# A change to a kernel

A Trainium2 kernel in raw Bass. Each change is traced through the code before it is run; then its result is given, and at the end why.

## The inputs

From the reference program:

~~~python
kernel_name = 'mk_dlrm_tower_d1_rec_r8_0ac960'
~~~

The reference program's inputs, by name, type and shape:

~~~text
dense_ctx: float32 [512, 16]
ids: int32 [512, 39]
tbl_0: float32 [125000, 16]
tbl_1: float32 [1250, 16]
tbl_2: float32 [12500, 16]
tbl_3: float32 [1000, 16]
tbl_4: float32 [1250, 16]
tbl_5: float32 [1250, 16]
tbl_6: float32 [1000, 16]
tbl_7: float32 [1000, 16]
tbl_8: float32 [12500, 16]
tbl_9: float32 [1000, 16]
tbl_10: float32 [12500, 16]
tbl_11: float32 [12500, 16]
tbl_12: float32 [125000, 16]
tbl_13: float32 [12500, 16]
tbl_14: float32 [1250, 16]
tbl_15: float32 [125000, 16]
tbl_16: float32 [12500, 16]
tbl_17: float32 [1000, 16]
tbl_18: float32 [12500, 16]
tbl_19: float32 [125000, 16]
tbl_20: float32 [1000, 16]
tbl_21: float32 [12500, 16]
tbl_22: float32 [12500, 16]
tbl_23: float32 [1250, 16]
tbl_24: float32 [125000, 16]
tbl_25: float32 [12500, 16]
tbl_26: float32 [1000, 16]
tbl_27: float32 [1000, 16]
tbl_28: float32 [12500, 16]
tbl_29: float32 [1250, 16]
tbl_30: float32 [1250, 16]
tbl_31: float32 [125000, 16]
tbl_32: float32 [1000, 16]
tbl_33: float32 [125000, 16]
tbl_34: float32 [12500, 16]
tbl_35: float32 [125000, 16]
tbl_36: float32 [1250, 16]
tbl_37: float32 [1000, 16]
tbl_38: float32 [125000, 16]
W_top1: float32 [272, 512]
b_top1: float32 [512]
W_top2: float32 [512, 256]
b_top2: float32 [256]
W_top3: float32 [256, 1]
L0_rec_w0: float32 [39, 39, 128]
L0_rec_w1: float32 [39, 64, 128]
L0_rec_w2: float32 [39, 64, 128]
L0_rec_b0: float32 [128]
L0_rec_b1: float32 [128]
L0_rec_b2: float32 [128]
~~~

## The kernel

This version passes the check below.

~~~python
import concourse.bass as bass
from concourse import mybir
from contextlib import ExitStack
BATCH, FIELDS, DIM = 512, 39, 16
PART = 128
OUT = 128
KEEP = OUT // 2
SUB = 32
N = DIM * SUB
CHUNKS = BATCH // SUB
BY = PART // SUB
GATHERS = -(-FIELDS // BY)
ROT = FIELDS // 2 + 1
ROT_PER_TILE = PART // FIELDS
T0 = -(-ROT // ROT_PER_TILE)
TURN = FIELDS + 1
ROWS0 = ROT_PER_TILE * TURN
LAST0 = (ROT - (T0 - 1) * ROT_PER_TILE) * TURN
T1 = -(-FIELDS // 2)
SKEW = 11
LAST = T1 - 1
TIMES = 5
LINES = TIMES * FIELDS
GT = 2
G0 = -(-T0 // GT)
G1 = T1 // GT
SPLIT = {0: (1,), 1: (2, 4, 6, 8), 2: (2, 5, 8)}
GROUPS = {0: G0, 1: G1, 2: G1}
WHOLE_SLOTS = 4
RAW_SLOTS = 2
PART_SLOTS = 4
LAG = 2
SECTION = 4
SECTIONS = T1 // SECTION
STORES = 2 * BY
FOLDS = 3
FIRST_ROWS, FIRST_KEPT = 11, 2
H1, H2, DENSE = 512, 256, 16
DENSE_AT = (0, 32, 64)
DENSE_ROWS = DENSE_AT[-1] + DENSE
def tiles_of(layer, g):
    return range(GT * g, min(T0 if layer == 0 else T1 - 1, GT * g + GT))
def whole_tiles(layer):
    return [t for g in range(GROUPS[layer]) if g not in SPLIT[layer] for t in tiles_of(layer, g)]
def split_tiles(layer):
    return [t for g in SPLIT[layer] for t in tiles_of(layer, g)]
def tower(nc, A, fields, out):
    fp32, fp32r, i32 = mybir.dt.float32, mybir.dt.float32r, mybir.dt.int32
    ALU, ACT = mybir.AluOpType, mybir.ActivationFunctionType
    RELU = ACT.Relu
    with ExitStack() as ctx:
        def sb(name, shape, dt=fp32):
            return ctx.enter_context(nc.sbuf_tensor(name, shape, dt))
        def bank(name):
            return ctx.enter_context(nc.psum_tensor(name, [PART, N], fp32))
        def sem(name):
            return ctx.enter_context(nc.semaphore(name))
        W = {n: len(whole_tiles(n)) for n in range(3)}
        P0, P1, P2 = (len(split_tiles(n)) for n in range(3))
        PARTS = P0 + P1 + P2 + 2
        w = [sb(f"w{n}", [PART, W[n], OUT]) for n in range(3)]
        w_high = sb("w_high", [PART, PARTS, OUT], fp32r)
        w_low = sb("w_low", [PART, PARTS, OUT], fp32r)
        wt3 = sb("wt3", [PART, H2 // PART])
        bias = sb("bias", [PART, 3])
        bt1 = sb("bt1", [PART, H1 // PART])
        bt2 = sb("bt2", [PART, H2 // PART])
        ident = sb("ident", [PART, PART])
        ids_all = sb("ids_all", [PART, CHUNKS, GATHERS], i32)
        base = sb("base", [PART, GATHERS], i32)
        rows_all = sb("rows_all", [PART, CHUNKS, GATHERS], i32)
        emb = [sb(f"emb{n}", [PART, GATHERS * DIM]) for n in range(2)]
        xt = sb("xt", [PART, 2, PART])
        rot = sb("rot", [PART, T0, N])
        rep = sb("rep", [ROWS0, N])
        bc = [sb(f"bc{n}", [PART, T1, N]) for n in range(2)]
        whole = sb("whole", [PART, WHOLE_SLOTS, GT, N])
        raw = sb("raw", [PART, RAW_SLOTS, GT, N])
        high = sb("high", [PART, PART_SLOTS, GT, N], fp32r)
        low = sb("low", [PART, PART_SLOTS, GT, N], fp32r)
        stack_raw = sb("stack_raw", [PART, N])
        stack = sb("stack", [PART, N], fp32r)
        direct = [sb("direct01", [PART, N]), sb("direct2", [PART, N])]
        halves = [sb(f"sum{n}", [PART, n * SUB]) for n in (8, 4, 2)]
        logits = sb("logits", [PART, 2, BATCH])
        dense = sb("dense", [PART, BATCH // PART, DENSE_ROWS])
        dense_parts = sb("dense_parts", [DENSE_ROWS, BATCH], fp32r)
        rows = bc[1][:, :, :].rearrange("p a n -> p (a n)").rearrange("p (t s) -> p t s", s=OUT)
        to_split = rows[:, 0:PARTS, :]
        w0_rev = rows[:, PARTS:PARTS + T0, :]
        wt1 = bc[0][:, 0:2, :]
        wt1_dense = bc[0][0:DENSE_ROWS, 2, :].rearrange("p (a s) -> p a s", s=OUT)
        wt1_parts = w_high[0:DENSE_ROWS, 0:H1 // OUT, :]
        wt2 = bc[0][:, 3:5, :].rearrange("p a (b n) -> p (a b) n", n=H2)
        h1 = whole[:, 0:2].rearrange("p a b n -> p (a b) n")
        h2 = whole[:, 2]
        y = whole[0:1, 3, 0]
        z = [bank(f"z{n}") for n in range(3)]
        xk = [bank(f"xk{n}") for n in range(2)]
        tp = bank("tp")
        top = [bank(f"top{n}") for n in range(2)]
        left0 = top[1][0:ROWS0, :]
        h1_banks = (top[0], top[1], tp, z[0])
        ids_in = sem("ids_in")
        w0_in = sem("w0_in")
        split_in = sem("split_in")
        w12_in = sem("w12_in")
        small_in = sem("small_in")
        small_top_in = sem("small_top_in")
        top_in = sem("top_in")
        ident_zero = sem("ident_zero")
        ident_ready = sem("ident_ready")
        w0_ready = sem("w0_ready")
        w_high_ready = sem("w_high_ready")
        w_low_ready = sem("w_low_ready")
        rows_ready = sem("rows_ready")
        gathered = [sem(f"gathered{n}") for n in range(2)]
        transposed = sem("transposed")
        xt_ready = sem("xt_ready")
        stored = sem("stored")
        rep_in = sem("rep_in")
        left_ready = sem("left_ready")
        rot_first = sem("rot_first")
        rot_rest = sem("rot_rest")
        bc_in = [[sem(f"bc_in{b}_{n}") for n in range(SECTIONS)] for b in range(2)]
        whole_ready = sem("whole_ready")
        whole_free = sem("whole_free")
        raw_ready = sem("raw_ready")
        high_ready = sem("high_ready")
        low_ready = sem("low_ready")
        parts_free = sem("parts_free")
        stack_ready = sem("stack_ready")
        stack_high = sem("stack_high")
        stack_low = sem("stack_low")
        stack_free = sem("stack_free")
        x_ready = [sem(f"x_ready{n}") for n in range(2)]
        d_ready = [sem(f"d_ready{n}") for n in range(3)]
        d_free = [sem(f"d_free{n}") for n in range(3)]
        folded = sem("folded")
        dense_zero = sem("dense_zero")
        dense_in = sem("dense_in")
        dense_t = sem("dense_t")
        dense_high = sem("dense_high")
        top_high = sem("top_high")
        top_parts = sem("top_parts")
        dense_ready = sem("dense_ready")
        h1_done = sem("h1_done")
        h1_ready = sem("h1_ready")
        h2_done = sem("h2_done")
        h2_ready = sem("h2_ready")
        y_done = sem("y_done")
        y_ready = sem("y_ready")
        written = sem("written")
        block = ctx.enter_context(nc.Block())
        CHUNK_ROWS = LINES * N
        ROWS = (ROWS0, PART, PART)
        PHASES = range(1, CHUNKS)
        IN = range(CHUNKS)
        STEPS = [(0, 0), (1, 0), (0, 1), (2, 0), (0, 2), (1, 1)]
        STEPS += [(layer, p + 2 - layer) for p in PHASES for layer in range(3) if p + 2 - layer in IN]
        EACH = [(layer, c, g) for layer, c in STEPS for g in range(GROUPS[layer])]
        WHOLE_NO = {x: n for n, x in enumerate(x for x in EACH if x[2] not in SPLIT[x[0]])}
        SPLIT_NO = {x: n for n, x in enumerate(x for x in EACH if x[2] in SPLIT[x[0]])}
        STACK_NO = {x: n for n, x in enumerate(x for x in STEPS if x[0])}
        FOLDED = [(0, 0), (1, 0), (0, 1), (0, 2), (1, 1)]
        FOLDED += [x for p in range(1, CHUNKS + 1) for x in ((2, p - 1), (0, p + 2), (1, p + 1)) if x[1] in IN]
        FOLD_NO = {x: n for n, x in enumerate(FOLDED)}
        PART_AT = {(layer, t): n for n, (layer, t) in enumerate((m, t) for m in range(3) for t in split_tiles(m))}
        WHOLE_AT = {(m, t): n for m in range(3) for n, t in enumerate(whole_tiles(m))}
        def wholes_to(layer, c, g):
            return max(WHOLE_NO[layer, c, h] for h in range(g + 1) if h not in SPLIT[layer]) + 1
        def splits_to(layer, c, g):
            return max(SPLIT_NO[layer, c, h] for h in range(g + 1) if h in SPLIT[layer]) + 1
        def layer0_read(engine, c):
            engine.wait_ge(whole_ready, wholes_to(0, c, G0 - 1))
            engine.wait_ge(raw_ready, splits_to(0, c, G0 - 1))
        def store_rows(queue, c, part):
            at, turns, again = c * CHUNK_ROWS, GATHERS * N, FIELDS * N
            first, width = (0, PART) if part == 0 else (PART // DIM, (GATHERS - PART // DIM) * DIM)
            for f in range(BY):
                if part and f == BY - 1:
                    width = (FIELDS - f * GATHERS - first) * DIM
                queue.dma_start(bass.AP(fields.tensor, at + f * turns + first * N, [[SUB, width], [again, TIMES], [1, SUB]]),
                                xt[0:width, part, None, f * SUB:(f + 1) * SUB].to_broadcast([width, TIMES, SUB])).then_inc(stored, 16)
        @block.sync
        def _(sp):
            sp.dma_start(ids_all[:, :, :], A["ids"]).then_inc(ids_in, 16)
            sp.dma_start(w[0][0:ROWS0, :, :], A["w0_whole"].rearrange("(t p) s -> p t s", p=ROWS0)).then_inc(w0_in, 16)
            sp.dma_start(to_split[0:ROWS0, 0:P0, :], A["w0_split"].rearrange("(t p) s -> p t s", p=ROWS0)).then_inc(w0_in, 16)
            sp.dma_start(w0_rev[0:ROWS0, :, :], A["w0_rev"].rearrange("(t p) s -> p t s", p=ROWS0)).then_inc(w0_in, 16)
            sp.dma_start(to_split[:, P0:PARTS, :], A["w12_split"].rearrange("(t p) s -> p t s", p=PART)).then_inc(split_in, 16)
            for layer in (1, 2):
                sp.dma_start(w[layer][:, :, :], A[f"w{layer}_whole"].rearrange("(t p) s -> p t s", p=PART)).then_inc(w12_in, 16)
            def store(c):
                sp.wait_ge(xt_ready, 2 * (c + 1))
                store_rows(sp, c, 0)
                if c:
                    store_rows(sp, c, 1)
                sp.wait_ge(stored, (c + 1) * 16 * STORES)
            def load_rotations(c):
                at = c * CHUNK_ROWS
                if c > 1:
                    sp.wait_ge(left_ready, c - 1)
                elif c:
                    layer0_read(sp, 0)
                for r in range(ROT_PER_TILE):
                    src = bass.AP(fields.tensor, at, [[N, TURN], [1, N]])
                    sp.dma_start(rep[r * TURN:(r + 1) * TURN, :], src).then_inc(rep_in, 16)
                if c > 1:
                    layer0_read(sp, c - 1)
                for first, last, arrived in ((0, GT, rot_first), (GT, T0, rot_rest)):
                    src = bass.AP(fields.tensor, at + first * ROT_PER_TILE * N, [[N, PART], [ROT_PER_TILE * N, last - first], [1, N]])
                    sp.dma_start(rot[:, first:last, :], src).then_inc(arrived, 16)
            def load_broadcasts(c, sections=range(SECTIONS)):
                at, b = c * CHUNK_ROWS, c % 2
                if c == 1:
                    sp.wait_ge(w0_ready, 2)
                    sp.wait_ge(w_high_ready, 2)
                    sp.wait_ge(w_low_ready, 2)
                for n in sections:
                    first, end = SECTION * n, min(LAST, SECTION * (n + 1))
                    if c >= 2:
                        g = (end - 1) // GT
                        sp.wait_ge(whole_ready, wholes_to(2, c - 2, g))
                        if g >= SPLIT[2][0]:
                            sp.wait_ge(raw_ready, splits_to(2, c - 2, g))
                    src = bass.AP(fields.tensor, at + (SKEW * first % FIELDS) * N, [[N, PART], [SKEW * N, end - first], [1, N]])
                    sp.dma_start(bc[b][:, first:end, :], src).then_inc(bc_in[b][n], 16)
                if SECTIONS - 1 not in sections:
                    return
                if c >= 2:
                    sp.wait_ge(stack_ready, STACK_NO[2, c - 2] + 1)
                for half in range(2):
                    src = bass.AP(fields.tensor, at + (SKEW * LAST % FIELDS) * N, [[N, KEEP], [1, N]])
                    sp.dma_start(bc[b][half * KEEP:(half + 1) * KEEP, LAST, :], src).then_inc(bc_in[b][SECTIONS - 1], 16)
            store(0)
            load_rotations(0)
            load_broadcasts(0, range(2))
            store(1)
            load_broadcasts(0, range(2, SECTIONS))
            load_rotations(1)
            load_broadcasts(1)
            store(2)
            load_rotations(2)
            for c in range(3, CHUNKS + 1):
                if c in IN:
                    store(c)
                    load_rotations(c)
                load_broadcasts(c - 1)
            sp.wait_ge(whole_ready, wholes_to(2, CHUNKS - 2, G1 - 1))
            sp.wait_ge(raw_ready, splits_to(2, CHUNKS - 2, G1 - 1))
            sp.wait_ge(stack_ready, STACK_NO[2, CHUNKS - 2] + 1)
            sp.dma_start(wt1[:, :, :], A["W_top1"][0:2 * OUT, :].rearrange("(t p) n -> p t n", p=PART)).then_inc(top_in, 16)
            for row in DENSE_AT:
                sp.dma_start(wt1_dense[row:row + DENSE, :, :], A["W_top1"][2 * OUT:2 * OUT + DENSE, :].rearrange("p (a s) -> p a s", s=OUT)).then_inc(top_in, 16)
            sp.dma_start(wt2[:, :, :], A["W_top2"].rearrange("(t p) n -> p t n", p=PART)).then_inc(top_in, 16)
            sp.wait_ge(y_ready, 1)
            sp.dma_start(out.rearrange("(a b) c -> a (b c)", a=1), y).then_inc(written, 16)
            sp.wait_ge(written, 16)
        @block.gpsimd
        def _(pool):
            pool.memset(dense[:, :, :], 0.0).then_inc(dense_zero, 1)
            pool.memset(ident[:, :], 0.0).then_inc(ident_zero, 1)
            pool.wait_ge(ident_zero, 1)
            pool.affine_select(out=ident[:, :], in_=ident[:, :], compare_op=ALU.not_equal, fill=1.0,
                               base=0, pattern=[[-1, PART]], channel_multiplier=1).then_inc(ident_ready, 1)
            pool.wait_ge(ids_in, 32)
            pool.tensor_tensor(rows_all[:, :, :], ids_all[:, :, :], base[:, None, :].to_broadcast([PART, CHUNKS, GATHERS]), ALU.add).then_inc(rows_ready, 1)
            pool.wait_ge(rows_ready, 1)
            def gather(c):
                if c >= 2:
                    pool.wait_ge(transposed, c - 1)
                for j in range(GATHERS):
                    pool.indirect_dma_start(emb[c % 2][:, j * DIM:(j + 1) * DIM], None, A["tables"],
                                            bass.IndirectOffsetOnAxis(rows_all[:, c, j:j + 1], 0)).then_inc(gathered[c % 2], 16)
            def landed(c):
                pool.wait_ge(gathered[c % 2], (c // 2 + 1) * 16 * GATHERS)
            issued = {"folds": 0, "stacks": 0}
            def own_done():
                if issued["folds"]:
                    pool.wait_ge(folded, FOLDS * issued["folds"])
                if issued["stacks"]:
                    pool.wait_ge(stack_low, issued["stacks"])
            def stack_part(layer, c):
                own_done()
                pool.wait_ge(stack_high, STACK_NO[layer, c] + 1)
                pool.tensor_tensor(stack[KEEP:PART, :], stack_raw[KEEP:PART, :], stack[KEEP:PART, :], ALU.subtract).then_inc(stack_low, 1)
                issued["stacks"] += 1
            def fold(layer, c):
                n = FOLDS * FOLD_NO[layer, c]
                part = (slice(0, KEEP), slice(KEEP, PART), slice(0, PART))[layer]
                column = layer // 2
                src, width = direct[column], N // 2
                own_done()
                pool.wait_ge(d_ready[layer], c + 1)
                pool.tensor_tensor(halves[0][part, :], src[part, 0:width], src[part, width:2 * width], ALU.add).then_inc(d_free[layer], 1)
                pool.wait_ge(d_free[layer], c + 1)
                pool.tensor_tensor(halves[1][part, :], halves[0][part, 0:width // 2], halves[0][part, width // 2:width], ALU.add).then_inc(folded, 1)
                pool.wait_ge(folded, n + 1)
                pool.tensor_tensor(halves[2][part, :], halves[1][part, 0:width // 4], halves[1][part, width // 4:width // 2], ALU.add).then_inc(folded, 1)
                pool.wait_ge(folded, n + 2)
                pool.tensor_tensor(logits[part, column, c * SUB:(c + 1) * SUB], halves[2][part, 0:SUB], halves[2][part, SUB:2 * SUB], ALU.add).then_inc(folded, 1)
                issued["folds"] += 1
            for c in range(4):
                gather(c)
            landed(2)
            landed(3)
            fold(0, 0)
            stack_part(1, 0)
            own_done()
            gather(4)
            landed(4)
            fold(1, 0)
            fold(0, 1)
            stack_part(2, 0)
            own_done()
            gather(5)
            landed(5)
            stack_part(1, 1)
            fold(0, 2)
            fold(1, 1)
            for p in range(1, CHUNKS + 1):
                if p > 1 and p + 4 in IN:
                    own_done()
                    gather(p + 4)
                    landed(p + 4)
                fold(2, p - 1)
                if p + 1 in IN:
                    stack_part(1, p + 1)
                if p + 2 in IN:
                    fold(0, p + 2)
                if p + 1 in IN:
                    fold(1, p + 1)
                if p in IN:
                    stack_part(2, p)
        @block.scalar
        def _(act):
            act.dma_start(base[:, :], A["base"]).then_inc(ids_in, 16)
            for layer in range(3):
                act.dma_start(bias[:, layer:layer + 1], A[f"L0_rec_b{layer}"].rearrange("(s a) -> s a", a=1)).then_inc(small_in, 16)
            act.wait_ge(dense_zero, 1)
            for row in DENSE_AT:
                act.dma_start(dense[:, :, row:row + DENSE], A["dense_ctx"].rearrange("(j p) c -> p j c", p=PART)).then_inc(dense_in, 16)
            with nc.allow_non_contiguous_dma(reason="small columns"):
                act.dma_start(wt3[:, :], A["W_top3"].rearrange("(t p) n -> p (t n)", p=PART)).then_inc(small_top_in, 16)
                act.dma_start(bt1[:, :], A["b_top1"].rearrange("(t p) -> p t", p=PART)).then_inc(small_top_in, 16)
                act.dma_start(bt2[:, :], A["b_top2"].rearrange("(t p) -> p t", p=PART)).then_inc(small_top_in, 16)
            def turned(c):
                act.wait_ge(transposed, c + 1)
                if c:
                    act.wait_ge(stored, c * 16 * STORES)
                rest = GATHERS * DIM - PART
                act.activation(xt[:, 0, :], tp[:, 0:PART], ACT.Copy).then_inc(xt_ready, 1)
                act.activation(xt[0:rest, 1, :], tp[0:rest, PART:2 * PART], ACT.Copy).then_inc(xt_ready, 1)
            def left_factor(c):
                act.wait_ge(rep_in, (c + 1) * 16 * ROT_PER_TILE)
                layer0_read(act, c - 1)
                act.activation(left0, rep[:, :], ACT.Copy).then_inc(left_ready, 1)
            def high_part(layer, c, g):
                k, m = SPLIT_NO[layer, c, g], ROWS[layer]
                act.wait_ge(raw_ready, k + 1)
                if k >= PART_SLOTS:
                    act.wait_ge(parts_free, k + 1 - PART_SLOTS)
                act.activation(high[0:m, k % PART_SLOTS], raw[0:m, k % RAW_SLOTS], ACT.Copy).then_inc(high_ready, 1)
            def stack_part(layer, c):
                n = STACK_NO[layer, c]
                act.wait_ge(stack_ready, n + 1)
                if n:
                    act.wait_ge(stack_free, n)
                act.activation(stack[:, :], stack_raw[:, :], ACT.Copy).then_inc(stack_high, 1)
            def kept(layer):
                for half in range(2):
                    act.activation(xk[layer][half * KEEP:(half + 1) * KEEP, :], z[layer][0:KEEP, :], RELU, bias=bias[0:KEEP, layer:layer + 1]).then_inc(x_ready[layer], 1)
            def layer0_out(c):
                act.wait_ge(whole_free, wholes_to(0, c, G0 - 1))
                if c:
                    act.wait_ge(d_free[0], c)
                else:
                    kept(0)
                act.activation(direct[0][0:KEEP, :], z[0][KEEP:OUT, :], RELU, bias=bias[KEEP:OUT, 0:1]).then_inc(d_ready[0], 1)
                if c:
                    act.wait_ge(stack_ready, STACK_NO[1, c - 1] + 1)
                    kept(0)
            def layer1_direct(c):
                act.wait_ge(stack_free, STACK_NO[1, c] + 1)
                if c:
                    act.wait_ge(d_free[1], c)
                act.activation(direct[0][KEEP:OUT, :], z[1][KEEP:OUT, :], RELU, bias=bias[KEEP:OUT, 1:2]).then_inc(d_ready[1], 1)
            def layer1_kept(c):
                if c:
                    act.wait_ge(stack_ready, STACK_NO[2, c - 1] + 1)
                kept(1)
            def layer2_out(c):
                act.wait_ge(stack_free, STACK_NO[2, c] + 1)
                if c:
                    act.wait_ge(d_free[2], c)
                act.activation(direct[1][:, :], z[2][:, :], RELU, bias=bias[:, 2:3]).then_inc(d_ready[2], 1)
            act.wait_ge(small_in, 48)
            act.wait_ge(dense_t, 1)
            act.activation(dense_parts[:, :], top[0][0:DENSE_ROWS, :], ACT.Copy).then_inc(dense_high, 1)
            act.wait_ge(w0_ready, 2)
            act.activation(w_high[0:ROWS0, 0:P0, :], to_split[0:ROWS0, 0:P0, :], ACT.Copy).then_inc(w_high_ready, 1)
            act.wait_ge(split_in, 16)
            act.activation(w_high[:, P0:PARTS, :], to_split[:, P0:PARTS, :], ACT.Copy).then_inc(w_high_ready, 1)
            turned(0)
            act.wait_ge(xt_ready, 2)
            store_rows(act, 0, 1)
            turned(1)
            for g in SPLIT[0]:
                high_part(0, 0, g)
            layer0_out(0)
            for g in SPLIT[1]:
                high_part(1, 0, g)
            stack_part(1, 0)
            left_factor(1)
            layer1_direct(0)
            layer1_kept(0)
            for g in SPLIT[0]:
                high_part(0, 1, g)
            turned(2)
            high_part(2, 0, SPLIT[2][0])
            layer0_out(1)
            for g in SPLIT[2][1:]:
                high_part(2, 0, g)
            stack_part(2, 0)
            left_factor(2)
            for g in SPLIT[0]:
                high_part(0, 2, g)
            high_part(1, 1, SPLIT[1][0])
            turned(3)
            for g in SPLIT[1][1:]:
                high_part(1, 1, g)
            stack_part(1, 1)
            left_factor(3)
            layer0_out(2)
            for p in range(1, CHUNKS + 1):
                if p + 2 in IN:
                    for g in SPLIT[0]:
                        high_part(0, p + 2, g)
                if p == 1:
                    layer1_direct(1)
                    layer1_kept(1)
                if p == CHUNKS:
                    act.wait_ge(top_in, 80)
                    act.wait_ge(stack_free, STACK_NO[1, CHUNKS - 1] + 1)
                    act.activation(wt1_parts, wt1_dense, ACT.Copy).then_inc(top_high, 1)
                layer2_out(p - 1)
                if p + 1 in IN:
                    high_part(1, p + 1, SPLIT[1][0])
                if p + 3 in IN:
                    turned(p + 3)
                if p + 1 in IN:
                    for g in SPLIT[1][1:]:
                        high_part(1, p + 1, g)
                    stack_part(1, p + 1)
                if p + 2 in IN:
                    layer0_out(p + 2)
                if p in IN:
                    high_part(2, p, SPLIT[2][0])
                if p + 1 in IN:
                    layer1_direct(p + 1)
                if p in IN:
                    for g in SPLIT[2][1:]:
                        high_part(2, p, g)
                if p + 3 in IN:
                    left_factor(p + 3)
                if p in IN:
                    stack_part(2, p)
                if p + 1 in IN:
                    layer1_kept(p + 1)
            act.wait_ge(small_top_in, 48)
            act.wait_ge(whole_free, len(WHOLE_NO))
            for m in range(H1 // PART):
                act.wait_ge(h1_done, m + 1)
                act.activation(h1[:, m, :], h1_banks[m][:, :], RELU, bias=bt1[:, m:m + 1]).then_inc(h1_ready, 1)
            for m in range(H2 // PART):
                act.wait_ge(h2_done, m + 1)
                act.activation(h2[:, m, :], z[1 + m][:, :], RELU, bias=bt2[:, m:m + 1]).then_inc(h2_ready, 1)
            act.wait_ge(y_done, 1)
            act.activation(y, xk[0][0:1, :], ACT.Copy).then_inc(y_ready, 1)
        @block.vector
        def _(dve):
            dve.wait_ge(w0_in, 48)
            nc.vector.tensor_tensor(w[0][0:ROWS0, :, :], w[0][0:ROWS0, :, :], w0_rev[0:ROWS0, 0:W[0], :], ALU.add).then_inc(w0_ready, 1)
            nc.vector.tensor_tensor(to_split[0:ROWS0, 0:P0, :], to_split[0:ROWS0, 0:P0, :], w0_rev[0:ROWS0, W[0]:T0, :], ALU.add).then_inc(w0_ready, 1)
            dve.wait_ge(w_high_ready, 1)
            dve.wait_ge(w0_ready, 2)
            nc.vector.tensor_tensor(w_low[0:ROWS0, 0:P0, :], to_split[0:ROWS0, 0:P0, :], w_high[0:ROWS0, 0:P0, :], ALU.subtract).then_inc(w_low_ready, 1)
            dve.wait_ge(split_in, 16)
            dve.wait_ge(w_high_ready, 2)
            nc.vector.tensor_tensor(w_low[:, P0:PARTS, :], to_split[:, P0:PARTS, :], w_high[:, P0:PARTS, :], ALU.subtract).then_inc(w_low_ready, 1)
            lower = slice(DENSE_AT[1], DENSE_AT[1] + DENSE)
            dve.wait_ge(dense_high, 1)
            nc.vector.tensor_tensor(dense_parts[lower, :], top[0][lower, :], dense_parts[lower, :], ALU.subtract).then_inc(dense_ready, 1)
            pending = []
            def low_part(layer, c, g):
                k, m = SPLIT_NO[layer, c, g], ROWS[layer]
                dve.wait_ge(high_ready, k + 1)
                nc.vector.tensor_tensor(low[0:m, k % PART_SLOTS], raw[0:m, k % RAW_SLOTS], high[0:m, k % PART_SLOTS], ALU.subtract).then_inc(low_ready, 1)
            def lows(age):
                for x in pending:
                    x[0] += 1
                while pending and pending[0][0] >= age:
                    low_part(*pending.pop(0)[1])
            def product(layer, c, g, left, right):
                m = ROWS[layer]
                if g in SPLIT[layer]:
                    k = SPLIT_NO[layer, c, g]
                    if k >= RAW_SLOTS:
                        dve.wait_ge(low_ready, k + 1 - RAW_SLOTS)
                    nc.vector.tensor_tensor(raw[0:m, k % RAW_SLOTS], left, right, ALU.mult).then_inc(raw_ready, 1)
                    pending.append([-1, (layer, c, g)])
                else:
                    n = WHOLE_NO[layer, c, g]
                    if n >= WHOLE_SLOTS:
                        dve.wait_ge(whole_free, n + 1 - WHOLE_SLOTS)
                    tiles = tiles_of(layer, g)
                    rows = LAST0 if layer == 0 and T0 - 1 in tiles else m
                    nc.vector.tensor_tensor(whole[0:rows, n % WHOLE_SLOTS, 0:len(tiles)], left, right, ALU.mult).then_inc(whole_ready, 1)
            def layer0(c):
                if c:
                    dve.wait_ge(left_ready, c)
                else:
                    dve.wait_ge(rep_in, 16 * ROT_PER_TILE)
                left = left0 if c else rep
                dve.wait_ge(rot_first, (c + 1) * 16)
                for g in range(G0):
                    if g == 1:
                        dve.wait_ge(rot_rest, (c + 1) * 16)
                    tiles = tiles_of(0, g)
                    m = LAST0 if T0 - 1 in tiles else ROWS0
                    product(0, c, g, rot[0:m, tiles[0]:tiles[-1] + 1, :], left[0:m, None, :].to_broadcast([m, len(tiles), N]))
                    lows(LAG)
            def fields_layer(layer, c):
                b, x = c % 2, xk[layer - 1]
                dve.wait_ge(x_ready[layer - 1], 2 * (c + 1))
                for g in range(G1):
                    if layer == 1 and g % (SECTION // GT) == 0:
                        n = g // (SECTION // GT)
                        dve.wait_ge(bc_in[b][n], (c // 2 + 1) * (16 if n < SECTIONS - 1 else 48))
                    tiles = tiles_of(layer, g)
                    product(layer, c, g, bc[b][:, tiles[0]:tiles[-1] + 1, :], x[:, None, :].to_broadcast([PART, len(tiles), N]))
                    lows(LAG)
                n = STACK_NO[layer, c]
                if n:
                    dve.wait_ge(stack_low, n)
                nc.vector.tensor_tensor(stack_raw[:, :], bc[b][:, LAST, :], x[:, :], ALU.mult).then_inc(stack_ready, 1)
                lows(LAG)
            for layer, c in STEPS:
                if layer:
                    fields_layer(layer, c)
                else:
                    layer0(c)
            lows(-2)
            dve.wait_ge(top_high, 1)
            lower = slice(DENSE_AT[2], DENSE_AT[2] + DENSE)
            nc.vector.tensor_tensor(wt1_parts[lower, :, :], wt1_dense[lower, :, :], wt1_parts[lower, :, :], ALU.subtract).then_inc(top_parts, 1)
        @block.tensor
        def _(pe):
            def transposes(c):
                pe.wait_ge(gathered[c % 2], (c // 2 + 1) * 16 * GATHERS)
                if c:
                    pe.wait_ge(xt_ready, 2 * c)
                nc.tensor.transpose(tp[:, 0:PART], emb[c % 2][:, 0:PART], ident[:, :])
                rest = GATHERS * DIM - PART
                nc.tensor.transpose(tp[0:rest, PART:2 * PART], emb[c % 2][:, PART:PART + rest], ident[:, :]).then_inc(transposed, 1)
            def split_group(layer, c, g):
                k, m = SPLIT_NO[layer, c, g], ROWS[layer]
                pe.wait_ge(low_ready, k + 1)
                for u, t in enumerate(tiles_of(layer, g)):
                    n, out_z = PART_AT[layer, t], z[layer][:, :]
                    nc.tensor.matmul(out_z, w_high[0:m, n, :], high[0:m, k % PART_SLOTS, u], start=False, stop=False)
                    nc.tensor.matmul(out_z, w_low[0:m, n, :], high[0:m, k % PART_SLOTS, u], start=False, stop=False)
                    ins = nc.tensor.matmul(out_z, w_high[0:m, n, :], low[0:m, k % PART_SLOTS, u], start=False, stop=False)
                ins.then_inc(parts_free, 1)
            def whole_group(layer, c, g):
                k = WHOLE_NO[layer, c, g]
                pe.wait_ge(whole_ready, k + 1)
                for u, t in enumerate(tiles_of(layer, g)):
                    m = LAST0 if layer == 0 and t == T0 - 1 else ROWS[layer]
                    ins = nc.tensor.matmul(z[layer][:, :], w[layer][0:m, WHOLE_AT[layer, t], :], whole[0:m, k % WHOLE_SLOTS, u],
                                           start=(t == 0), stop=(layer == 0 and t == T0 - 1))
                ins.then_inc(whole_free, 1)
            def stacked(layer, c):
                n = PARTS - 3 + layer
                pe.wait_ge(stack_low, STACK_NO[layer, c] + 1)
                nc.tensor.matmul(z[layer][:, :], w_high[:, n, :], stack[:, :], start=False, stop=False)
                nc.tensor.matmul(z[layer][:, :], w_low[:, n, :], stack[:, :], start=False, stop=True).then_inc(stack_free, 1)
            def keep_busy(times):
                for _ in range(times):
                    nc.tensor.matmul(top[0][:, :], ident[:, :], w[1][:, 0:N // OUT, :], start=True, stop=True)
            def one_layer(layer, c):
                if c:
                    pe.wait_ge(d_ready[layer], c)
                    if layer < 2:
                        pe.wait_ge(x_ready[layer], 2 * c)
                for g in range(GROUPS[layer]):
                    if g in SPLIT[layer]:
                        split_group(layer, c, g)
                    else:
                        whole_group(layer, c, g)
                    if (layer, c, g) == (0, 0, 0):
                        transposes(1)
                if layer:
                    stacked(layer, c)
            pe.wait_ge(ident_ready, 1)
            pe.wait_ge(dense_in, 48)
            for j in range(BATCH // PART):
                ins = nc.tensor.transpose(top[0][0:DENSE_ROWS, j * PART:(j + 1) * PART], dense[:, j, :], ident[:, :])
            ins.then_inc(dense_t, 1)
            transposes(0)
            pe.wait_ge(w0_ready, 2)
            pe.wait_ge(w12_in, 32)
            pe.wait_ge(w_low_ready, 2)
            pe.wait_ge(dense_ready, 1)
            keep_busy(FIRST_ROWS)
            for layer, c in STEPS:
                one_layer(layer, c)
                if layer == 0 and c == 0:
                    keep_busy(FIRST_KEPT)
                if layer and c == 0:
                    transposes(layer + 1)
                if layer == 0 and c >= 3 and c + 1 in IN:
                    transposes(c + 1)
            pe.wait_ge(top_in, 80)
            pe.wait_ge(top_parts, 1)
            pe.wait_ge(xt_ready, 2 * CHUNKS)
            pe.wait_ge(x_ready[0], 2 * CHUNKS)
            pe.wait_ge(d_ready[0], CHUNKS)
            for m in range(H1 // PART):
                nc.tensor.matmul(h1_banks[m][:, :], wt1_parts[:, m, :], dense_parts[:, :], start=True, stop=False)
            for at, width, last in ((0, BATCH - SUB, False), (BATCH - SUB, SUB, True)):
                pe.wait_ge(folded, FOLDS * (FOLD_NO[2, CHUNKS - 1 if last else CHUNKS - 2] + 1))
                if not last:
                    pe.wait_ge(folded, FOLDS * (FOLD_NO[1, CHUNKS - 2] + 1))
                for m in range(H1 // PART):
                    for t in range(2):
                        ins = nc.tensor.matmul(h1_banks[m][:, at:at + width], wt1[:, t, m * PART:(m + 1) * PART], logits[:, t, at:at + width],
                                               start=False, stop=(last and t == 1))
                    if last:
                        ins.then_inc(h1_done, 1)
            pe.wait_ge(x_ready[1], 2 * CHUNKS)
            pe.wait_ge(d_ready[1], CHUNKS)
            pe.wait_ge(d_ready[2], CHUNKS)
            for t in range(H1 // PART):
                pe.wait_ge(h1_ready, t + 1)
                for m in range(H2 // PART):
                    ins = nc.tensor.matmul(z[1 + m][:, :], wt2[:, t, m * PART:(m + 1) * PART], h1[:, t, :], start=(t == 0), stop=(t == H1 // PART - 1))
                    if t == H1 // PART - 1:
                        ins.then_inc(h2_done, 1)
            pe.wait_ge(stack_ready, len(STACK_NO))
            for t in range(H2 // PART):
                pe.wait_ge(h2_ready, t + 1)
                ins = nc.tensor.matmul(xk[0][0:1, :], wt3[:, t:t + 1], h2[:, t, :], start=(t == 0), stop=(t == H2 // PART - 1))
            ins.then_inc(y_done, 1)
def kernel(**inputs):
    import numpy as _np
    import concourse.bacc as _bacc
    from concourse import mybir as _mybir
    from concourse.bass_utils import run_bass_kernel_spmd as _run
    nc = _bacc.Bacc("TRN2", target_bir_lowering=False, num_devices=1)
    given = {k: _np.ascontiguousarray(v) for k, v in inputs.items()
             if k not in ("L0_rec_w0", "L0_rec_w1", "L0_rec_w2", "ids") and not k.startswith("tbl_")}
    tables = [_np.asarray(inputs[f"tbl_{f}"]) for f in range(FIELDS)]
    given["tables"] = _np.concatenate(tables, axis=0)
    starts = [0]
    for t in tables:
        starts.append(starts[-1] + t.shape[0])
    ids = _np.zeros((BY * GATHERS, BATCH), _np.int32)
    ids[0:FIELDS] = _np.asarray(inputs["ids"]).T
    given["ids"] = _np.ascontiguousarray(ids.reshape(BY, GATHERS, CHUNKS, SUB).transpose(0, 3, 2, 1).reshape(PART, CHUNKS, GATHERS))
    base = _np.zeros(BY * GATHERS, _np.int32)
    base[0:FIELDS] = starts[0:FIELDS]
    given["base"] = _np.repeat(base.reshape(BY, GATHERS), SUB, axis=0)
    w0 = _np.asarray(inputs["L0_rec_w0"])
    r, i = _np.arange(ROT)[:, None], _np.arange(FIELDS)[None, :]
    j = (i + r) % FIELDS
    fwd, rev = _np.zeros((2, T0 * ROT_PER_TILE, TURN, OUT), w0.dtype)
    fwd[0:ROT, 0:FIELDS] = w0[i + 0 * r, j]
    rev[1:ROT, 0:FIELDS] = w0[j, i + 0 * r][1:]
    fwd, rev = fwd.reshape(T0, ROWS0, OUT), rev.reshape(T0, ROWS0, OUT)
    given["w0_whole"] = _np.ascontiguousarray(fwd[whole_tiles(0)].reshape(-1, OUT))
    given["w0_split"] = _np.ascontiguousarray(fwd[split_tiles(0)].reshape(-1, OUT))
    given["w0_rev"] = _np.ascontiguousarray(rev[whole_tiles(0) + split_tiles(0)].reshape(-1, OUT))
    t, p = _np.arange(T1)[:, None], _np.arange(PART)[None, :]
    p = _np.where(t == LAST, p % KEEP, p)
    field, channel = (SKEW * t + p) % FIELDS, p % KEEP
    w1, w2 = (_np.asarray(inputs[f"L0_rec_w{n}"])[field, channel] for n in (1, 2))
    given["w1_whole"] = _np.ascontiguousarray(w1[whole_tiles(1)].reshape(-1, OUT))
    given["w2_whole"] = _np.ascontiguousarray(w2[whole_tiles(2)].reshape(-1, OUT))
    given["w12_split"] = _np.concatenate([w1[split_tiles(1)], w2[split_tiles(2)], w1[[LAST]], w2[[LAST]]]).reshape(-1, OUT)
    arrays, aps = {}, {}
    for name, a in given.items():
        arrays["in_" + name] = a
        aps[name] = nc.dram_tensor("in_" + name, a.shape, _mybir.dt.from_np(a.dtype), kind="ExternalInput").ap()
    fields = nc.dram_tensor("fields", (CHUNKS * LINES * N,), _mybir.dt.float32).ap()
    out = nc.dram_tensor("out_y", (BATCH, 1), _mybir.dt.float32, kind="ExternalOutput").ap()
    tower(nc, aps, fields, out)
    result = _run(nc, [arrays], core_ids=[0])
    return result.results[0]["out_y"]
~~~

## The check

Each version is built for the chip and then run in the instruction-level simulator with its race detector on. The run must end, and the outputs must be finite and agree with the reference within bounds. A version can fail by a data race, a semaphore race, a deadlock, NaN or inf, wrong values, a read of memory that it has not written, or a refusal by the build. The simulator fills memory that was never written with NaN and refuses most reads of bytes that still belong to an earlier tile.

## Change 1, to the kernel above

~~~diff
--- before.py
+++ after.py
@@ -10,6 +10,7 @@
 CHUNKS = BATCH // SUB
 BY = PART // SUB
 GATHERS = -(-FIELDS // BY)
+FIRST_PART = PART // DIM
 ROT = FIELDS // 2 + 1
 ROT_PER_TILE = PART // FIELDS
 T0 = -(-ROT // ROT_PER_TILE)
@@ -34,7 +35,7 @@
 SECTIONS = T1 // SECTION
 STORES = 2 * BY
 FOLDS = 3
-FIRST_ROWS, FIRST_KEPT = 11, 2
+FIRST_ROWS, FIRST_KEPT = 10, 2
 H1, H2, DENSE = 512, 256, 16
 DENSE_AT = (0, 32, 64)
 DENSE_ROWS = DENSE_AT[-1] + DENSE
@@ -114,6 +115,8 @@
         w_high_ready = sem("w_high_ready")
         w_low_ready = sem("w_low_ready")
         rows_ready = sem("rows_ready")
+        first_gathered = sem("first_gathered")
+        first_turned = sem("first_turned")
         gathered = [sem(f"gathered{n}") for n in range(2)]
         transposed = sem("transposed")
         xt_ready = sem("xt_ready")
@@ -162,6 +165,7 @@
         WHOLE_NO = {x: n for n, x in enumerate(x for x in EACH if x[2] not in SPLIT[x[0]])}
         SPLIT_NO = {x: n for n, x in enumerate(x for x in EACH if x[2] in SPLIT[x[0]])}
         STACK_NO = {x: n for n, x in enumerate(x for x in STEPS if x[0])}
+        BY_VECTOR = {STEPS[n + 1]: STEPS[n] for n in (1, 3, 5)}
         FOLDED = [(0, 0), (1, 0), (0, 1), (0, 2), (1, 1)]
         FOLDED += [x for p in range(1, CHUNKS + 1) for x in ((2, p - 1), (0, p + 2), (1, p + 1)) if x[1] in IN]
         FOLD_NO = {x: n for n, x in enumerate(FOLDED)}
@@ -171,17 +175,24 @@
             return max(WHOLE_NO[layer, c, h] for h in range(g + 1) if h not in SPLIT[layer]) + 1
         def splits_to(layer, c, g):
             return max(SPLIT_NO[layer, c, h] for h in range(g + 1) if h in SPLIT[layer]) + 1
+        def rows_there(engine, c):
+            chunks = c // 2 + 1
+            engine.wait_ge(gathered[c % 2], 16 * (GATHERS * chunks - (FIRST_PART if c % 2 == 0 else 0)))
         def layer0_read(engine, c):
             engine.wait_ge(whole_ready, wholes_to(0, c, G0 - 1))
             engine.wait_ge(raw_ready, splits_to(0, c, G0 - 1))
-        def store_rows(queue, c, part):
+        def store_rows(queue, c, part, groups=range(BY)):
             at, turns, again = c * CHUNK_ROWS, GATHERS * N, FIELDS * N
             first, width = (0, PART) if part == 0 else (PART // DIM, (GATHERS - PART // DIM) * DIM)
-            for f in range(BY):
+            for f in groups:
                 if part and f == BY - 1:
                     width = (FIELDS - f * GATHERS - first) * DIM
                 queue.dma_start(bass.AP(fields.tensor, at + f * turns + first * N, [[SUB, width], [again, TIMES], [1, SUB]]),
                                 xt[0:width, part, None, f * SUB:(f + 1) * SUB].to_broadcast([width, TIMES, SUB])).then_inc(stored, 16)
+        def load_left(queue, c):
+            for r in range(ROT_PER_TILE):
+                src = bass.AP(fields.tensor, c * CHUNK_ROWS, [[N, TURN], [1, N]])
+                queue.dma_start(rep[r * TURN:(r + 1) * TURN, :], src).then_inc(rep_in, 16)
         @block.sync
         def _(sp):
             sp.dma_start(ids_all[:, :, :], A["ids"]).then_inc(ids_in, 16)
@@ -192,10 +203,13 @@
             for layer in (1, 2):
                 sp.dma_start(w[layer][:, :, :], A[f"w{layer}_whole"].rearrange("(t p) s -> p t s", p=PART)).then_inc(w12_in, 16)
             def store(c):
-                sp.wait_ge(xt_ready, 2 * (c + 1))
+                sp.wait_ge(xt_ready, 2 * (c + 1) if c else 1)
                 store_rows(sp, c, 0)
                 if c:
                     store_rows(sp, c, 1)
+                else:
+                    sp.wait_ge(xt_ready, 2)
+                    store_rows(sp, c, 1, range(BY // 2))
                 sp.wait_ge(stored, (c + 1) * 16 * STORES)
             def load_rotations(c):
                 at = c * CHUNK_ROWS
@@ -203,9 +217,8 @@
                     sp.wait_ge(left_ready, c - 1)
                 elif c:
                     layer0_read(sp, 0)
-                for r in range(ROT_PER_TILE):
-                    src = bass.AP(fields.tensor, at, [[N, TURN], [1, N]])
-                    sp.dma_start(rep[r * TURN:(r + 1) * TURN, :], src).then_inc(rep_in, 16)
+                if c:
+                    load_left(sp, c)
                 if c > 1:
                     layer0_read(sp, c - 1)
                 for first, last, arrived in ((0, GT, rot_first), (GT, T0, rot_rest)):
@@ -271,10 +284,11 @@
                 if c >= 2:
                     pool.wait_ge(transposed, c - 1)
                 for j in range(GATHERS):
+                    landing = first_gathered if c == 0 and j < FIRST_PART else gathered[c % 2]
                     pool.indirect_dma_start(emb[c % 2][:, j * DIM:(j + 1) * DIM], None, A["tables"],
-                                            bass.IndirectOffsetOnAxis(rows_all[:, c, j:j + 1], 0)).then_inc(gathered[c % 2], 16)
+                                            bass.IndirectOffsetOnAxis(rows_all[:, c, j:j + 1], 0)).then_inc(landing, 16)
             def landed(c):
-                pool.wait_ge(gathered[c % 2], (c // 2 + 1) * 16 * GATHERS)
+                rows_there(pool, c)
             issued = {"folds": 0, "stacks": 0}
             def own_done():
                 if issued["folds"]:
@@ -285,7 +299,7 @@
                 own_done()
                 pool.wait_ge(stack_high, STACK_NO[layer, c] + 1)
                 pool.tensor_tensor(stack[KEEP:PART, :], stack_raw[KEEP:PART, :], stack[KEEP:PART, :], ALU.subtract).then_inc(stack_low, 1)
-                issued["stacks"] += 1
+                issued["stacks"] = STACK_NO[layer, c] + 1
             def fold(layer, c):
                 n = FOLDS * FOLD_NO[layer, c]
                 part = (slice(0, KEEP), slice(KEEP, PART), slice(0, PART))[layer]
@@ -306,17 +320,14 @@
             landed(2)
             landed(3)
             fold(0, 0)
-            stack_part(1, 0)
             own_done()
             gather(4)
             landed(4)
             fold(1, 0)
             fold(0, 1)
-            stack_part(2, 0)
             own_done()
             gather(5)
             landed(5)
-            stack_part(1, 1)
             fold(0, 2)
             fold(1, 1)
             for p in range(1, CHUNKS + 1):
@@ -346,11 +357,15 @@
                 act.dma_start(bt1[:, :], A["b_top1"].rearrange("(t p) -> p t", p=PART)).then_inc(small_top_in, 16)
                 act.dma_start(bt2[:, :], A["b_top2"].rearrange("(t p) -> p t", p=PART)).then_inc(small_top_in, 16)
             def turned(c):
-                act.wait_ge(transposed, c + 1)
-                if c:
+                if c:
+                    act.wait_ge(transposed, c + 1)
                     act.wait_ge(stored, c * 16 * STORES)
+                else:
+                    act.wait_ge(first_turned, 1)
                 rest = GATHERS * DIM - PART
                 act.activation(xt[:, 0, :], tp[:, 0:PART], ACT.Copy).then_inc(xt_ready, 1)
+                if c == 0:
+                    act.wait_ge(transposed, 1)
                 act.activation(xt[0:rest, 1, :], tp[0:rest, PART:2 * PART], ACT.Copy).then_inc(xt_ready, 1)
             def left_factor(c):
                 act.wait_ge(rep_in, (c + 1) * 16 * ROT_PER_TILE)
@@ -373,6 +388,7 @@
                     act.activation(xk[layer][half * KEEP:(half + 1) * KEEP, :], z[layer][0:KEEP, :], RELU, bias=bias[0:KEEP, layer:layer + 1]).then_inc(x_ready[layer], 1)
             def layer0_out(c):
                 act.wait_ge(whole_free, wholes_to(0, c, G0 - 1))
+                act.wait_ge(parts_free, splits_to(0, c, G0 - 1))
                 if c:
                     act.wait_ge(d_free[0], c)
                 else:
@@ -404,7 +420,9 @@
             act.activation(w_high[:, P0:PARTS, :], to_split[:, P0:PARTS, :], ACT.Copy).then_inc(w_high_ready, 1)
             turned(0)
             act.wait_ge(xt_ready, 2)
-            store_rows(act, 0, 1)
+            store_rows(act, 0, 1, range(BY // 2, BY))
+            act.wait_ge(stored, 16 * STORES)
+            load_left(act, 0)
             turned(1)
             for g in SPLIT[0]:
                 high_part(0, 0, g)
@@ -413,10 +431,10 @@
                 high_part(1, 0, g)
             stack_part(1, 0)
             left_factor(1)
+            for g in SPLIT[0]:
+                high_part(0, 1, g)
             layer1_direct(0)
             layer1_kept(0)
-            for g in SPLIT[0]:
-                high_part(0, 1, g)
             turned(2)
             high_part(2, 0, SPLIT[2][0])
             layer0_out(1)
@@ -517,6 +535,9 @@
                     tiles = tiles_of(layer, g)
                     rows = LAST0 if layer == 0 and T0 - 1 in tiles else m
                     nc.vector.tensor_tensor(whole[0:rows, n % WHOLE_SLOTS, 0:len(tiles)], left, right, ALU.mult).then_inc(whole_ready, 1)
+            def stack_part(layer, c):
+                dve.wait_ge(stack_high, STACK_NO[layer, c] + 1)
+                nc.vector.tensor_tensor(stack[KEEP:PART, :], stack_raw[KEEP:PART, :], stack[KEEP:PART, :], ALU.subtract).then_inc(stack_low, 1)
             def layer0(c):
                 if c:
                     dve.wait_ge(left_ready, c)
@@ -531,6 +552,8 @@
                     m = LAST0 if T0 - 1 in tiles else ROWS0
                     product(0, c, g, rot[0:m, tiles[0]:tiles[-1] + 1, :], left[0:m, None, :].to_broadcast([m, len(tiles), N]))
                     lows(LAG)
+                    if g == 0 and (0, c) in BY_VECTOR:
+                        stack_part(*BY_VECTOR[0, c])
             def fields_layer(layer, c):
                 b, x = c % 2, xk[layer - 1]
                 dve.wait_ge(x_ready[layer - 1], 2 * (c + 1))
@@ -558,10 +581,14 @@
         @block.tensor
         def _(pe):
             def transposes(c):
-                pe.wait_ge(gathered[c % 2], (c // 2 + 1) * 16 * GATHERS)
-                if c:
+                if c:
+                    rows_there(pe, c)
                     pe.wait_ge(xt_ready, 2 * c)
-                nc.tensor.transpose(tp[:, 0:PART], emb[c % 2][:, 0:PART], ident[:, :])
+                    nc.tensor.transpose(tp[:, 0:PART], emb[c % 2][:, 0:PART], ident[:, :])
+                else:
+                    pe.wait_ge(first_gathered, 16 * FIRST_PART)
+                    nc.tensor.transpose(tp[:, 0:PART], emb[c % 2][:, 0:PART], ident[:, :]).then_inc(first_turned, 1)
+                    rows_there(pe, c)
                 rest = GATHERS * DIM - PART
                 nc.tensor.transpose(tp[0:rest, PART:2 * PART], emb[c % 2][:, PART:PART + rest], ident[:, :]).then_inc(transposed, 1)
             def split_group(layer, c, g):
@@ -571,7 +598,8 @@
                     n, out_z = PART_AT[layer, t], z[layer][:, :]
                     nc.tensor.matmul(out_z, w_high[0:m, n, :], high[0:m, k % PART_SLOTS, u], start=False, stop=False)
                     nc.tensor.matmul(out_z, w_low[0:m, n, :], high[0:m, k % PART_SLOTS, u], start=False, stop=False)
-                    ins = nc.tensor.matmul(out_z, w_high[0:m, n, :], low[0:m, k % PART_SLOTS, u], start=False, stop=False)
+                    ins = nc.tensor.matmul(out_z, w_high[0:m, n, :], low[0:m, k % PART_SLOTS, u], start=False,
+                                           stop=(layer == 0 and c == 0 and t == split_tiles(0)[-1]))
                 ins.then_inc(parts_free, 1)
             def whole_group(layer, c, g):
                 k = WHOLE_NO[layer, c, g]
@@ -579,7 +607,7 @@
                 for u, t in enumerate(tiles_of(layer, g)):
                     m = LAST0 if layer == 0 and t == T0 - 1 else ROWS[layer]
                     ins = nc.tensor.matmul(z[layer][:, :], w[layer][0:m, WHOLE_AT[layer, t], :], whole[0:m, k % WHOLE_SLOTS, u],
-                                           start=(t == 0), stop=(layer == 0 and t == T0 - 1))
+                                           start=(t == 0), stop=(layer == 0 and c > 0 and t == T0 - 1))
                 ins.then_inc(whole_free, 1)
             def stacked(layer, c):
                 n = PARTS - 3 + layer
@@ -588,13 +616,16 @@
                 nc.tensor.matmul(z[layer][:, :], w_low[:, n, :], stack[:, :], start=False, stop=True).then_inc(stack_free, 1)
             def keep_busy(times):
                 for _ in range(times):
-                    nc.tensor.matmul(top[0][:, :], ident[:, :], w[1][:, 0:N // OUT, :], start=True, stop=True)
+                    nc.tensor.matmul(z[2][:, :], ident[:, :], w[1][:, 0:N // OUT, :], start=True, stop=True)
             def one_layer(layer, c):
                 if c:
                     pe.wait_ge(d_ready[layer], c)
                     if layer < 2:
                         pe.wait_ge(x_ready[layer], 2 * c)
-                for g in range(GROUPS[layer]):
+                groups = list(range(GROUPS[layer]))
+                if layer == 0 and c == 0:
+                    groups.sort(key=lambda g: g in SPLIT[0])
+                for g in groups:
                     if g in SPLIT[layer]:
                         split_group(layer, c, g)
                     else:
@@ -609,11 +640,10 @@
                 ins = nc.tensor.transpose(top[0][0:DENSE_ROWS, j * PART:(j + 1) * PART], dense[:, j, :], ident[:, :])
             ins.then_inc(dense_t, 1)
             transposes(0)
+            pe.wait_ge(w12_in, 32)
+            keep_busy(FIRST_ROWS)
             pe.wait_ge(w0_ready, 2)
-            pe.wait_ge(w12_in, 32)
             pe.wait_ge(w_low_ready, 2)
-            pe.wait_ge(dense_ready, 1)
-            keep_busy(FIRST_ROWS)
             for layer, c in STEPS:
                 one_layer(layer, c)
                 if layer == 0 and c == 0:
@@ -624,6 +654,7 @@
                     transposes(c + 1)
             pe.wait_ge(top_in, 80)
             pe.wait_ge(top_parts, 1)
+            pe.wait_ge(dense_ready, 1)
             pe.wait_ge(xt_ready, 2 * CHUNKS)
             pe.wait_ge(x_ready[0], 2 * CHUNKS)
             pe.wait_ge(d_ready[0], CHUNKS)
~~~

### Trace

1. Hunks in order.
- Constants: `FIRST_PART` = 8, `FIRST_ROWS` 11 → 10.
- New semaphores `first_gathered`, `first_turned`; new map `BY_VECTOR`.
- `rows_there` replaces the `gathered` counts; `store_rows` takes groups; `load_left` is factored out.
- SP: `store(0)` starts at `xt_ready` 1 and stores part 1 for groups 0, 1. ACT stores groups 2, 3 and loads `rep` for chunk 0.
- Pool: eight gathers of chunk 0 go to `first_gathered`; the first three `stack_part` calls leave; `issued["stacks"]` is set from `STACK_NO`.
- ACT: `turned(0)` is split in two; `layer0_out` also waits on `parts_free`; `high_part(0, 1, 1)` moves ahead of `layer1_direct(0)`.
- DVE: gains `stack_part`, writing `stack`.
- PE: `transposes(0)` is split around `first_turned`; stop flags change; `keep_busy` writes `z[2]`, not `top[0]`; layer 0 chunk 0 runs groups 0, 2, 3, 1; `dense_ready` moves to the end.

2. Gather counts. Chunk 0 puts 8 × 16 = 128 on `first_gathered` and 2 × 16 = 32 on `gathered[0]`. `rows_there` asks 16·(10−8) = 32 for c = 0, 16·(20−8) = 192 for c = 2, and 16·(80−8) = 1152 for c = 14. The sums are 2+10 = 12 gathers and 2+70 = 72 gathers, so they match. Could a chunk 2 completion fill the 32? `gather(2)` waits `transposed` ≥ 1, which follows PE's wait. Odd chunks keep their old counts.

3. Stores. SP issues 4 DMAs for part 0 and 2 for part 1; ACT issues f = 2 (width 32) and f = 3 (width (39−30−8)·16 = 16). The total is 8 × 16 = 128. Both SP and ACT wait for 128 before reading `fields`, and chunk 1 stores need `xt_ready` 4, which ACT raises later. ACT's `load_left` adds 48 to `rep_in`; SP's chunk 1 load first passes `layer0_read(sp, 0)`, after DVE has consumed the 48.

4. Stack by DVE. `STEPS[1..6]` = (1,0), (0,1), (2,0), (0,2), (1,1), (0,3), so the map is (0,1)→(1,0), (0,2)→(2,0), (0,3)→(1,1), with stack numbers 0, 1, 2. DVE reads `stack_raw` after `stack_high`, itself after `stack_ready`, so its own write has completed. Can two engines mix increments of `stack_low`? Pool's first is number 3: it needs `stack_high` 4, hence `stack_ready` 4, hence DVE's `wait_ge(stack_low, 3)`. The order holds. Pool then sets `issued["stacks"]` = 4, a true completion count. The new operands are SBUF on DVE with an fp32r output, as in `low_part`.

5. Deadlock question. PE's `stacked(1, 0)` needs `stack_low` 1, given after DVE's group 0 of (0,1). That product is whole number 9 and needs `whole_free` 6, meaning (1,0,3) done, before `stacked`. It also needs `left_ready` 1, from ACT's `left_factor(1)`, after ACT's `stack_part(1, 0)`. ACT's `high_part(0, 1, 1)` has k = 5 and needs `parts_free` 2 and DVE's group 1 product, neither behind `layer1_direct(0)`. DVE's groups 2 and 3 need `whole_free` 7 and 8, still inside (1,0). Similarly `stack_low` 2 comes in (0,2) after `left_factor(2)`; ACT's `stack_part(1, 1)` needs `stack_free` 2, which PE then reaches. In the steady loop Pool is as before. No cycle appears.

6. Layer 0, chunk 0 on PE. Order 0, 2, 3, 1: whole tiles 0, 1, 4, 5, 6, then split tiles 2, 3. `start` is on t = 0 and `stop` on t = 3, which is last. DVE's low for group 1 is issued after group 3 (age 2), with `whole_free` not needed before number 4. `layer0_out(0)` asks `parts_free` 1, so ACT cannot read `z[0]` early. For c > 0 the last tile 6 stops the group and `whole_free` covers it.

7. `keep_busy` on `z[2]`. Its inputs are `ident` and `w[1]`, covered by `ident_ready` and `w12_in` 32. `z[2]` has no reader until layer 2 chunk 0, which opens with `start=True` at t = 0. ACT and DVE read `top[0]` for the dense parts; PE's next write there follows `dense_ready`. That removal closes.

8. The split `turned(0)`. PE runs:
`nc.tensor.transpose(tp[:, 0:PART], ...).then_inc(first_turned, 1)`, then `rows_there(pe, c)`, then `nc.tensor.transpose(tp[0:rest, PART:2 * PART], ...)`, rest = 32.
ACT runs `act.wait_ge(first_turned, 1)` and then `act.activation(xt[:, 0, :], tp[:, 0:PART], ACT.Copy)`.
`tp` is `[128, 512]` fp32, 2048 bytes per partition, exactly one bank. ACT reads bytes 0–511 on partitions 0–127; PE writes bytes 512–1023 on partitions 0–31. The bytes are disjoint, but both touch the same bank in quadrant 0.

9. Does any wait order this pair? PE's second transpose waits only `gathered[0]` ≥ 32, raised by gathers 8 and 9, which know nothing of ACT. `xt_ready` is waited only for c > 0. ACT waits `transposed` only after its first copy. Before the change, `act.wait_ge(transposed, c + 1)` preceded both reads. The Trainium skill's "PSUM — Partial Sum Buffer" page says a TensorE write and a ScalarE read in one bank and quadrant collide even on disjoint columns, and asks for semaphores by bank and quadrant. Nothing here supplies one.

10. Can timing hide it? ACT reaches `turned(0)` after two weight copies that hang on `w0_ready` and `split_in`; the last two gathers land independently. Either order, or an overlap, is possible. A detector working from ordering flags it; one looking only at simulated overlap might not.

11. Other chunks: for c > 0 ACT waits `transposed` c + 1 before reading, and PE waits `xt_ready` 2c before writing, so the pair exists only at c = 0. Values there would be right if the accesses fall apart in time.

12. Weighing. Counts, stack handover, stop flags and progress all close. What remains is one unordered same-bank pair on `tp`, present on every schedule as a missing order, and met very early. The forecast is a PSUM bank conflict between PE's second transpose and ACT's first copy, with some chance that simulated timing keeps them apart.

Verdict before the run: it fails with a data race (chance of passing: 32 in 100).

### Result

The version failed with a data race.

~~~text
PsumBankConflict: PSUM bank conflict (core 0): Activation READ(tp) and the earlier PE WRITE(tp) both use PSUM bank 5, partitions 0-31, and nothing orders them: the earlier instruction is PE instruction #6 and engine Activation is only synchronized with PE instructions through #5.
Prior Instruction I-3903 :  PE Matmult wait:S[gathered0]>=32 out=[dt.float32@tp_set+128:[[512, 32], [1, 128]]] in=[dt.float32@ident_set:[[128, 128], [1, 128]], dt.float32@emb0_set+128:[[160, 128], [1, 32]]] start_tensor_calc=True stop_tensor_calc=True is_transpose=True tile_size=(128, 32) tile_position=(0, 0)  update:S[transposed]++1
Current Instruction I-1755 : ACT Activation wait:S[first_turned]>=1 out=[dt.float32@xt_set:[[256, 128], [1, 128]]] in=[dt.float32@tp_set:[[512, 128], [1, 128]], 0, 1, 0] func=ActivationFunctionType.Copy  update:S[xt_ready]++1
~~~

## Trying a fix

Steps 8 and 9 found it: PE instruction #6, which writes `tp_set+128` after `gathered0>=32`, and the ACT read after `first_turned>=1` share bank 5, partitions 0-31. ACT is synchronized only through #5. PE must wait for that read before its second transpose.

~~~diff
--- before.py
+++ after.py
@@ -589,4 +589,5 @@
                     pe.wait_ge(first_gathered, 16 * FIRST_PART)
                     nc.tensor.transpose(tp[:, 0:PART], emb[c % 2][:, 0:PART], ident[:, :]).then_inc(first_turned, 1)
+                    pe.wait_ge(xt_ready, 1)
                     rows_there(pe, c)
                 rest = GATHERS * DIM - PART
~~~

The first `xt_ready` increment follows ACT's read, so the second transpose now comes after it, and `transposed` still orders the second copy. ACT's earlier waits need only PE's dense transposes, DVE's weight work and loads, so no cycle appears. Later waits keep their counts. The stack handover between DVE and Pool also closes on recount; a fault hidden by this early stop remains the main risk. Chance of passing: 87 in 100.

The patched version passed the check.

The run confirms that `pe.wait_ge(xt_ready, 1)` ends the fault; the patched version was not run on a chip. It cures it by ordering two accesses that share a bank. "PE must wait" is too strong: ACT could wait on `transposed` before its first copy, losing the early start. Given up is that copy's overlap with the second transpose. ACT makes that copy after its waits on `w0_ready` and `split_in`, so the second transpose and `keep_busy(FIRST_ROWS)`, which change 1 had moved ahead of PE's own wait on `w0_ready`, now come after those too. "ACT's earlier waits need only" leaves out Pool's `dense_zero` and PE's `first_turned`.

## Why change 1 failed

The Trainium skill's page "PSUM — Partial Sum Buffer" gives the rule: a TensorE write and a ScalarE read must be kept apart by bank and quadrant, so disjoint columns do not help. Before the change, `act.wait_ge(transposed, c + 1)` came before both copies.

On a chip an overlap raises `PSUM_COLLISION` (status 1004) and mostly returns wrong data to the reader; whether the timing overlaps there was not run.

The trace in hindsight. The forecast of the failure was right, and steps 8 and 9 decided it. Recounted against the code, these hold: 32, 192 and 1152 on `gathered[0]`; 128 on `stored` and 48 on `rep_in`; whole number 9 needing `whole_free` 6; split number 5 needing `parts_free` 2; stack numbers 0, 1, 2. Step 10 left open whether the checker flags a missing order or only a simulated overlap. The message settles it with "nothing orders them". In step 9, "know nothing of ACT" is too wide: gathers 8 and 9 follow `ids_in` 32, half of it from ACT's `base` load. That load is issued before the copy and does not order the pair. The trace named no second fault, and the stack handover and reordered layer 0 that it closed also stand in the patched version, which passed.

To carry over. When one wait that guarded two PSUM reads is split so that the first read starts earlier, check whether the producer's next write falls in the same bank and 32-partition quadrant, even at disjoint columns, and which wait holds that write back.
